# Talking-head attention block with group norm, depthwise convolution and residual

A Trainium2 kernel in raw Bass, and a series of changes to it. Each change is traced through the code, then its result is given.

The kernel processes 64 pairs of images; `rounds` runs pair 0, a `Fori` over the middle pairs and the last pair on every engine. SP loads `xs` and the residual `res` and stores the result. PE does the group sums, the q, k and v projections as three-term split products, the logits, the head mixing, the attention product and the output projection. ACT copies PSUM results out, takes the exponentials and starts the depthwise convolution, DVE does the statistics, the other convolution taps, the score reductions and the final sums, and Pool prepares `qmix`, `x_lo`, `mixw` and the residual bias. Hand-placed semaphores, most of whose thresholds grow with the pair index, order the engines' accesses to the shared SBUF buffers and to the four two-bank PSUM tensors.

## The inputs

The reference program's inputs, by name, type and shape:

~~~text
x: float32 [128, 384, 14, 14]
L0_conv_qw: float32 [256, 384]
L0_conv_qb: float32 [256]
L0_conv_q_s: float32 [256]
L0_conv_q_t: float32 [256]
L0_conv_kw: float32 [256, 384]
L0_conv_kb: float32 [256]
L0_conv_k_s: float32 [256]
L0_conv_k_t: float32 [256]
L0_conv_vw: float32 [1024, 384]
L0_conv_vb: float32 [1024]
L0_conv_v_s: float32 [1024]
L0_conv_v_t: float32 [1024]
L0_conv_lvw: float32 [1024, 3, 3]
L0_conv_lvb: float32 [1024]
L0_conv_lv_s: float32 [1024]
L0_conv_lv_t: float32 [1024]
L0_conv_th1w: float32 [8, 8]
L0_conv_th1b: float32 [8]
L0_conv_th2w: float32 [8, 8]
L0_conv_th2b: float32 [8]
L0_conv_ab: float32 [8, 196]
L0_conv_pw: float32 [384, 1024]
L0_conv_pb: float32 [384]
L0_conv_p_s: float32 [384]
L0_conv_p_t: float32 [384]
~~~

## The kernel

This version passes the check below.

~~~python
import numpy as np
import concourse.bass as bass
from concourse import mybir
from contextlib import ExitStack
BATCH, DIM, RES = 128, 384, 14
PIX = RES * RES
NH, KD, D = 8, 32, 128
DH = NH * D
GROUPS, GC = 32, DIM // 32
P = 128
PAIRS = BATCH // 2
CT = DIM // P
QT = NH * KD // P
VT = DH // P
COLS = 2 * PIX
HP = NH * RES
PITCH = RES + 1
HALF = RES // 2 * PITCH
HR = P // KD
VPAD = 32 * PITCH
ACC_ROWS = 2 * RES + 1
IMG = (RES + 1) * RES
ACC = ACC_ROWS * RES
WINDOW = (2 * RES - 1) * RES
BANK = 512
TAPS = [k for k in range(9) if k != 4]
SCALE = KD ** -0.5
EPS = 1e-5
NPAR = 3 * 12 + 3 * CT + 3 * VT + 9 * VT
def build(nc, A, out):
    f32, f32r = mybir.dt.float32, mybir.dt.float32r
    ALU, ACT = mybir.AluOpType, mybir.ActivationFunctionType
    MUL, ADD, SUB = ALU.mult, ALU.add, ALU.subtract
    with ExitStack() as ctx:
        def sb(name, shape, dt=f32):
            return ctx.enter_context(nc.sbuf_tensor(name, shape, dt))
        def sem(name):
            return ctx.enter_context(nc.semaphore(name))
        w_hi = sb("w_hi", [P, CT, 12 * P], f32r)
        w_lo = sb("w_lo", [P, CT, 12 * P], f32r)
        wp_hi = sb("wp_hi", [P, VT, DIM], f32r)
        wp_lo = sb("wp_lo", [P, VT, DIM], f32r)
        par = sb("par", [P, NPAR])
        th1 = sb("th1", [P, QT, NH])
        bias = sb("bias", [HP, WINDOW])
        kron2 = sb("kron2", [HP, NH, RES])
        ident = sb("ident", [P, P])
        g_sum = sb("g_sum", [P, CT, GROUPS])
        g_bc = sb("g_bc", [GROUPS, CT, P])
        small = sb("small", [HP, 2 * NH + RES + 1])
        abx = sb("abx", [HP, WINDOW])
        kron1 = sb("kron1", [HP, NH, RES])
        mhalf = sb("mhalf", [GROUPS, 2])
        xs = sb("xs", [P, CT, 2, PIX])
        bst = sb("bst", [P, 2 * CT, 6])
        mv = sb("mv", [P, 2 * CT, 2])
        mean_sq = sb("mean_sq", [P, 2 * CT])
        gs = sb("gs", [GROUPS, 2, 2])
        g_msq = sb("g_msq", [GROUPS, 2])
        g_var = sb("g_var", [GROUPS, 2])
        g_val = sb("g_val", [GROUPS, 2, 2])
        ab = sb("ab", [P, CT, 2, 2])
        x_hi = sb("x_hi", [P, CT, COLS], f32r)
        x_lo = sb("x_lo", [P, CT, COLS], f32r)
        q = sb("q", [P, QT, COLS])
        k = sb("k", [P, QT, COLS])
        qa = sb("qa", [P, 4 * RES * HP])
        probs = sb("probs", [P, 2, RES, 2 * HALF])
        nmax = sb("nmax", [HP, 2, RES])
        rowsum = sb("rowsum", [HP, 2, RES])
        rinv = sb("rinv", [HP, 2, RES])
        mixw = sb("mixw", [P, 2, RES, HP])
        vpad = sb("vpad", [P, VT, VPAD])
        vt = sb("vt", [P, 2, DH])
        acc = sb("acc", [P, VT, ACC])
        o_hi = sb("o_hi", [P, VT, COLS], f32r)
        o_lo = sb("o_lo", [P, VT, COLS], f32r)
        res = sb("res", [P, CT, COLS])
        psA = ctx.enter_context(nc.psum_tensor("psA", [P, 2, BANK], f32))
        psL = ctx.enter_context(nc.psum_tensor("psL", [P, 2, BANK], f32))
        psM = ctx.enter_context(nc.psum_tensor("psM", [P, 2, BANK], f32))
        psP = ctx.enter_context(nc.psum_tensor("psP", [P, 2, BANK], f32))
        qmix = qa[:, :].rearrange("p (k b m) -> p k b m", k=QT, b=2 * RES)
        attn = qa[0:HALF, :].rearrange("p (i j g n) -> p i j g n", i=2, j=2, g=NH)
        stage_w = qa[:, 0:CT * 12 * P].rearrange("p (k m) -> p k m", k=CT)
        stage_p = acc[:, :, :].rearrange("p c n -> p (c n)")[:, 0:VT * DIM].rearrange("p (k m) -> p k m", k=VT)
        at = [0]
        def part(n, groups):
            v = par[:, at[0]:at[0] + n * groups]
            at[0] += n * groups
            return v.rearrange("p (a c) -> p a c", a=groups) if groups > 1 else v
        qkv_b, qkv_s, qkv_t = part(12, 1), part(12, 1), part(12, 1)
        p_b, p_s, p_t = part(CT, 1), part(CT, 1), part(CT, 1)
        l_b, l_s, l_t = part(VT, 1), part(VT, 1), part(VT, 1)
        taps = part(9, VT)
        th1r, th2r = small[:, 0:NH], small[:, NH:2 * NH]
        delta, th1b = small[:, 2 * NH:2 * NH + RES], small[:, 2 * NH + RES:2 * NH + RES + 1]
        x_pairs = A["x"].rearrange("(t i) (k p) n -> t k p i n", i=2, p=P)
        o_pairs = out.rearrange("(t i) (k p) n -> t k p i n", i=2, p=P)
        s_w, s_wp, s_par = sem("s_w"), sem("s_wp"), sem("s_par")
        s_x, s_res = sem("s_x"), sem("s_res")
        s_store = sem("s_store")
        s_kron1, s_kron2, s_c = sem("s_kron1"), sem("s_kron2"), sem("s_c")
        s_whi, s_prep, s_zero, s_biasmm = sem("s_whi"), sem("s_prep"), sem("s_zero"), sem("s_biasmm")
        s_ready = sem("s_ready")
        s_v_mm, s_qk_mm, s_proj_mm = sem("s_v_mm"), sem("s_qk_mm"), sem("s_proj_mm")
        s_logit_mm, s_vt_mm, s_mix_mm, s_av_mm = sem("s_logit_mm"), sem("s_vt_mm"), sem("s_mix_mm"), sem("s_av_mm")
        s_gsum_mm, s_gbc_mm = sem("s_gsum_mm"), sem("s_gbc_mm")
        s_v_sb, s_conv0, s_qk_sb, s_exp = sem("s_v_sb"), sem("s_conv0"), sem("s_qk_sb"), sem("s_exp")
        s_xhi, s_vt_sb, s_mix_sb, s_relu = sem("s_xhi"), sem("s_vt_sb"), sem("s_mix_sb"), sem("s_relu")
        s_conv, s_score, s_rinv = sem("s_conv"), sem("s_score"), sem("s_rinv")
        s_out, s_add, s_olo = sem("s_out"), sem("s_add"), sem("s_olo")
        s_bst, s_mv, s_msq, s_stat = sem("s_bst"), sem("s_mv"), sem("s_msq"), sem("s_stat")
        s_gs, s_gmsq, s_gvar, s_gval, s_ab, s_xn = (sem(n) for n in ("s_gs", "s_gmsq", "s_gvar", "s_gval", "s_ab", "s_xn"))
        s_qmix, s_resb, s_rstd, s_xlo, s_mixw = sem("s_qmix"), sem("s_resb"), sem("s_rstd"), sem("s_xlo"), sem("s_mixw")
        block = ctx.enter_context(nc.Block())
        N_PAR_DMA = 9
        def keys(img, b):
            return probs[0:HP, img, b, :].rearrange("p (r w) -> p r w", w=PITCH)[:, :, 0:RES]
        def group(b):
            return b // 4
        def wait_alone(eng, semaphore, value):
            eng.wait_ge(semaphore, value)
            eng.nop(nofuse=True)
        def rounds(eng, step):
            step(0, True, False)
            with eng.Fori(1, PAIRS - 1) as t:
                step(t, False, False)
            step(PAIRS - 1, False, True)
        @block.sync
        def _(sp):
            sp.dma_start(stage_w, A["wqkv"].rearrange("(k p) m -> p k m", p=P)).then_inc(s_w, 16)
            for kt in range(CT):
                sp.dma_start(xs[:, kt, :, :], x_pairs[0, kt]).then_inc(s_x, 16)
            sp.dma_start(stage_p, A["wp"].rearrange("(k p) m -> p k m", p=P)).then_inc(s_wp, 16)
            sp.wait_ge(s_zero, 1)
            for dst, src in ((par[:, :], A["par"]), (th1[:, :, :], A["th1"]), (ident[:, :], A["ident"]),
                             (g_sum[:, :, :], A["g_sum"]), (g_bc[:, :, :], A["g_bc"]), (small[:, :], A["small"]),
                             (abx[:, :], A["abx"]),
                             (mixw[HP:HP + 1, 0, :, :], A["th2b"]), (mixw[HP:HP + 1, 1, :, :], A["th2b"])):
                sp.dma_start(dst, src).then_inc(s_par, 16)
            def residual(t):
                sp.wait_ge(s_store, 48 * (t - 1))
                for kt in range(CT):
                    sp.dma_start(res[:, kt, :].rearrange("p (i n) -> p i n", i=2),
                                 x_pairs[t - 1, kt]).then_inc(s_res, 16)
            def store(t):
                for kt in range(CT):
                    sp.wait_ge(s_out, 3 * (t - 1) + kt + 1)
                    sp.dma_start(o_pairs[t - 1, kt],
                                 res[:, kt, :].rearrange("p (i n) -> p i n", i=2)).then_inc(s_store, 16)
            def step(t, first, last):
                if not first:
                    residual(t)
                if not last:
                    sp.wait_ge(s_xhi, t + 1)
                    sp.wait_ge(s_xlo, t + 1)
                    for kt in range(CT):
                        sp.dma_start(xs[:, kt, :, :], x_pairs[t + 1, kt]).then_inc(s_x, 16)
                if not first:
                    store(t)
            rounds(sp, step)
            residual(PAIRS)
            store(PAIRS)
            sp.wait_ge(s_store, 48 * PAIRS)
        @block.tensor
        def _(pe):
            def split3(dst, terms, hi, lo, m0, rhi, rlo):
                for c in range(terms):
                    for n, (w, r) in enumerate(((lo, rhi), (hi, rlo), (hi, rhi))):
                        last = nc.tensor.matmul(dst, w[:, c, m0:m0 + P], r[:, c, :], start=(c == 0 and n == 0),
                                                stop=(c == terms - 1 and n == 2))
                return last
            def group_sums(p):
                pe.wait_ge(s_stat, p + 1)
                for kt in range(CT):
                    last = nc.tensor.matmul(psP[0:GROUPS, 1, 0:4], g_sum[:, kt, :],
                                            mv[:, 2 * kt:2 * kt + 2, :].rearrange("p i s -> p (i s)"),
                                            start=(kt == 0), stop=(kt == CT - 1))
                last.then_inc(s_gsum_mm, 1)
            def group_broadcast(p):
                pe.wait_ge(s_gval, p + 1)
                for kt in range(CT):
                    last = nc.tensor.matmul(psP[:, 1, 8 + 4 * kt:12 + 4 * kt], g_bc[:, kt, :],
                                            g_val[:, :, :].rearrange("p i s -> p (i s)"), start=True, stop=True)
                last.then_inc(s_gbc_mm, 1)
            def project(t):
                for m in range(CT):
                    if m == 0:
                        pe.wait_ge(s_relu, 8 * t)
                        pe.wait_ge(s_olo, 8 * t)
                        pe.wait_ge(s_out, 3 * (t - 1))
                    elif m == 1:
                        pe.wait_ge(s_ab, min(t + 1, PAIRS) if isinstance(t, int) else t + 1)
                    else:
                        pe.wait_ge(s_out, 3 * (t - 1) + 1)
                    split3(psP[:, m % 2, 0:COLS], VT, wp_hi, wp_lo, m * P, o_hi, o_lo).then_inc(s_proj_mm, 1)
            pe.wait_ge(s_kron1, 1)
            nc.tensor.matmul(psP[0:HP, 0, 0:WINDOW], kron1[:, :, :].rearrange("p g i -> p (g i)"), abx[:, :],
                             start=True, stop=True).then_inc(s_biasmm, 1)
            group_sums(0)
            group_broadcast(0)
            pe.wait_ge(s_prep, 2)
            def step(t, first, last):
                pe.wait_ge(s_xhi, t + 1)
                pe.wait_ge(s_xlo, t + 1)
                for m in range(VT):
                    if m >= 2:
                        pe.wait_ge(s_v_sb, VT * t + m - 1)
                    elif not first:
                        pe.wait_ge(s_add, 8 * t - 1 + m)
                    split3(psA[:, m % 2, 0:COLS], CT, w_hi, w_lo, (4 + m) * P, x_hi, x_lo).then_inc(s_v_mm, 1)
                for m in range(4):
                    if m >= 2:
                        pe.wait_ge(s_qk_sb, 4 * t + m - 1)
                    else:
                        pe.wait_ge(s_v_sb, VT * t + 7 + m)
                    split3(psA[:, m % 2, 0:COLS], CT, w_hi, w_lo, m * P, x_hi, x_lo).then_inc(s_qk_mm, 1)
                if not first:
                    project(t)
                if not last:
                    if not first:
                        pe.wait_ge(s_out, 3 * (t - 1) + 2)
                    group_sums(t + 1)
                pe.wait_ge(s_qk_sb, 4 * (t + 1))
                pe.wait_ge(s_qmix, 16 * (t + 1))
                for n in range(RES):
                    img, b0 = n // 7, 2 * (n % 7)
                    if n >= 2 or not first:
                        pe.wait_ge(s_score, 28 * t + 2 * n - 2)
                    for b in (b0, b0 + 1):
                        for kt in range(QT):
                            mm = nc.tensor.matmul(psL[0:HP, n % 2, (b - b0) * PIX:(b - b0 + 1) * PIX],
                                                  qmix[:, kt, img * RES + b, :], k[:, kt, img * PIX:(img + 1) * PIX],
                                                  start=(kt == 0), stop=(kt == QT - 1))
                    mm.then_inc(s_logit_mm, 1)
                    if n == 6 and not last:
                        group_broadcast(t + 1)
                for img in range(2):
                    use = 11 * img
                    def bank_free(use):
                        ago = use - 2
                        tt = t
                        if ago < 0:
                            if first:
                                return
                            ago, tt = ago + 22, t - 1
                        i, n = divmod(ago, 11)
                        if n < 4:
                            pe.wait_ge(s_vt_sb, 8 * tt + 4 * i + n + 1)
                        else:
                            pe.wait_ge(s_mix_sb, 14 * tt + 7 * i + n - 3)
                    for n in range(4):
                        jc, cg = divmod(n, 2)
                        bank_free(use)
                        for c in range(4):
                            at_ = PITCH + 1 + img * PITCH * PITCH + jc * (RES // 2) * PITCH
                            mm = nc.tensor.transpose(psM[0:HALF, use % 2, c * P:(c + 1) * P],
                                                     vpad[:, 4 * cg + c, at_:at_ + HALF], ident[:, :])
                        mm.then_inc(s_vt_mm, 1)
                        use += 1
                    for n in range(7):
                        bank_free(use)
                        pe.wait_ge(s_exp, 28 * t + 14 * img + 2 * n + 2)
                        pe.wait_ge(s_mixw, 8 * t + 4 * img + group(2 * n + 1) + 1)
                        bank = psM[0:HALF, use % 2, 0:4 * HP].rearrange("p (j g b i) -> p j g b i", j=2, g=NH, b=2)
                        for jc in range(2):
                            for b in range(2):
                                mm = nc.tensor.matmul(bank[:, jc, :, b, :],
                                                      probs[0:HP + 1, img, 2 * n + b, jc * HALF:(jc + 1) * HALF],
                                                      mixw[0:HP + 1, img, 2 * n + b, :].rearrange("p (g i) -> p g i", g=NH),
                                                      start=True, stop=True)
                        mm.then_inc(s_mix_mm, 1)
                        use += 1
                    pe.wait_ge(s_vt_sb, 8 * t + 4 * img + 4)
                    pe.wait_ge(s_mix_sb, 14 * t + 7 * img + 7)
                    for n in range(4):
                        u = 4 * img + n
                        if u < 2:
                            pe.wait_ge(s_qk_sb, 4 * t + 3 + u)
                        else:
                            pe.wait_ge(s_add, 8 * t + u - 1)
                        for e in range(2):
                            g = 2 * n + e
                            for jc in range(2):
                                mm = nc.tensor.matmul(psA[:, u % 2, e * PIX:(e + 1) * PIX],
                                                      vt[0:HALF, jc, g * D:(g + 1) * D], attn[:, img, jc, g, :],
                                                      start=(jc == 0), stop=(jc == 1))
                        mm.then_inc(s_av_mm, 1)
            rounds(pe, step)
            project(PAIRS)
        @block.scalar
        def _(act):
            act.wait_ge(s_w, 16)
            nc.scalar.copy(w_hi[:, :, :], stage_w).then_inc(s_whi, 1)
            act.wait_ge(s_wp, 16)
            nc.scalar.copy(wp_hi[:, :, :], stage_p).then_inc(s_whi, 1)
            def x_high(p):
                act.wait_ge(s_xn, 6 * (p + 1))
                nc.scalar.copy(x_hi[:, :, :], xs[:, :, :, :].rearrange("p k i n -> p k (i n)")).then_inc(s_xhi, 1)
            x_high(0)
            def conv_centre(t, c):
                act.wait_ge(s_v_sb, VT * t + c + 1)
                src = vpad[:, c, PITCH + 1:PITCH + 1 + ACC_ROWS * PITCH].rearrange("p (r w) -> p r w", w=PITCH)
                nc.scalar.activation(acc[:, c, :].rearrange("p (r w) -> p r w", w=RES), src[:, :, 0:RES],
                                     ACT.Identity, bias=l_t[:, c:c + 1], scale=taps[:, c, 4:5]).then_inc(s_conv0, 1)
            def relu(t, img, n):
                act.wait_ge(s_add, 8 * t + 4 * img + n + 1)
                nc.scalar.activation(o_hi[:, 2 * n:2 * n + 2, img * PIX:(img + 1) * PIX],
                                     acc[:, 2 * n:2 * n + 2, img * IMG:img * IMG + PIX], ACT.Relu).then_inc(s_relu, 1)
            act.wait_ge(s_ready, 1)
            def step(t, first, last):
                if not first:
                    act.wait_ge(s_vt_mm, 8 * t)
                    act.wait_ge(s_conv, 64 * t)
                    act.wait_ge(s_olo, 8 * t)
                else:
                    act.wait_ge(s_prep, 2)
                for m in range(VT):
                    act.wait_ge(s_v_mm, VT * t + m + 1)
                    at_ = PITCH + 1
                    dst = vpad[:, m, at_:at_ + 2 * PITCH * PITCH].rearrange("p (i r w) -> p i r w", i=2, w=PITCH)
                    nc.scalar.activation(dst[:, :, 0:RES, 0:RES],
                                         psA[:, m % 2, 0:COLS].rearrange("p (i r w) -> p i r w", i=2, w=RES),
                                         ACT.Identity, bias=qkv_t[:, 4 + m:5 + m],
                                         scale=qkv_s[:, 4 + m:5 + m]).then_inc(s_v_sb, 1)
                    if m:
                        conv_centre(t, m - 1)
                conv_centre(t, VT - 1)
                for m in range(4):
                    act.wait_ge(s_qk_mm, 4 * t + m + 1)
                    if m == 0 and not first:
                        act.wait_ge(s_qmix, 16 * t)
                    if m == 2 and not first:
                        act.wait_ge(s_logit_mm, 14 * t)
                    dst = (q if m < 2 else k)[:, m % 2, :]
                    nc.scalar.activation(dst, psA[:, m % 2, 0:COLS], ACT.Identity, bias=qkv_t[:, m:m + 1],
                                         scale=qkv_s[:, m:m + 1]).then_inc(s_qk_sb, 1)
                if not first:
                    act.wait_ge(s_rinv, 2 * t)
                for n in range(2 * RES):
                    img, b = divmod(n, RES)
                    act.wait_ge(s_score, 28 * t + n + 1)
                    row = keys(img, b)
                    nc.scalar.activation(row, row, ACT.Exp,
                                         bias=nmax[:, img, b:b + 1], scale=-1.0,
                                         accum_out=rowsum[:, img, b:b + 1]).then_inc(s_exp, 1)
                if not last:
                    act.wait_ge(s_qk_mm, 4 * (t + 1))
                    x_high(t + 1)
                for img in range(2):
                    for n in range(4):
                        jc, cg = divmod(n, 2)
                        act.wait_ge(s_vt_mm, 8 * t + 4 * img + n + 1)
                        if n == 0 and (img or not first):
                            act.wait_ge(s_av_mm, 8 * t + 4 * img)
                        nc.scalar.copy(vt[0:HALF, jc, cg * BANK:(cg + 1) * BANK],
                                       psM[0:HALF, (11 * img + n) % 2, :]).then_inc(s_vt_sb, 1)
                    for n in range(7):
                        act.wait_ge(s_mix_mm, 14 * t + 7 * img + n + 1)
                        src = psM[0:HALF, (11 * img + 4 + n) % 2, 0:4 * HP].rearrange("p (j g m) -> p j g m", j=2, g=NH)
                        nc.scalar.copy(attn[:, img, :, :, 2 * n * RES:(2 * n + 2) * RES], src).then_inc(s_mix_sb, 1)
                    if img == 0 and not first:
                        act.wait_ge(s_proj_mm, 3 * t)
                    for n in range(4):
                        relu(t, img, n)
            rounds(act, step)
        @block.vector
        def _(dve):
            nc.vector.memset(mixw[:, :, :, :], 0.0).then_inc(s_zero, 1)
            nc.vector.memset(probs[:, :, :, :], 1.0)
            nc.vector.memset(vpad[:, :, :], 0.0)
            nc.vector.memset(mhalf[:, :], -0.5)
            dve.wait_ge(s_par, 16 * N_PAR_DMA)
            for dst, src, signal in ((kron2, th2r, s_kron2), (kron1, th1r, s_kron1)):
                nc.vector.tensor_tensor(dst[:, :, :], src.unsqueeze(2).broadcast_to([HP, NH, RES]),
                                        delta.unsqueeze(1).broadcast_to([HP, NH, RES]), MUL).then_inc(signal, 1)
            nc.vector.tensor_tensor(qkv_b, qkv_b, qkv_s, MUL)
            nc.vector.tensor_tensor(p_b, p_b, p_s, MUL)
            nc.vector.tensor_tensor(l_b, l_b, l_s, MUL)
            nc.vector.tensor_tensor(taps, taps, l_s.unsqueeze(2).broadcast_to([P, VT, 9]), MUL).then_inc(s_c, 1)
            dve.wait_ge(s_c, 1)
            nc.vector.tensor_tensor(qkv_t, qkv_t, qkv_b, ADD)
            nc.vector.tensor_tensor(p_t, p_t, p_b, ADD)
            nc.vector.tensor_tensor(l_t, l_t, l_b, ADD).then_inc(s_ready, 1)
            def stats(p):
                dve.wait_ge(s_x, 48 * (p + 1))
                for n in range(2 * CT):
                    nc.vector.bn_stats(bst[:, n, :], xs[:, n // 2, n % 2, :]).then_inc(s_bst, 1)
                wait_alone(dve, s_bst, 6 * (p + 1))
                for n in range(2 * CT):
                    nc.vector.bn_aggr(mv[:, n, :], bst[:, n, :]).then_inc(s_mv, 1)
                dve.wait_ge(s_mv, 6 * (p + 1))
                nc.vector.tensor_tensor(mean_sq[:, :], mv[:, :, 0], mv[:, :, 0], MUL).then_inc(s_msq, 1)
                dve.wait_ge(s_msq, p + 1)
                nc.vector.tensor_tensor(mv[:, :, 1], mv[:, :, 1], mean_sq[:, :], ADD).then_inc(s_stat, 1)
            def group_variance(p):
                dve.wait_ge(s_gsum_mm, p + 1)
                nc.vector.tensor_copy(gs[:, :, :].rearrange("p i s -> p (i s)"), psP[0:GROUPS, 1, 0:4]).then_inc(s_gs, 1)
                dve.wait_ge(s_gs, p + 1)
                nc.vector.tensor_tensor(g_msq[:, :], gs[:, :, 0], gs[:, :, 0], MUL).then_inc(s_gmsq, 1)
                dve.wait_ge(s_gmsq, p + 1)
                nc.vector.scalar_tensor_tensor(g_var[:, :], gs[:, :, 1], EPS, g_msq[:, :], ADD, SUB).then_inc(s_gvar, 1)
            def group_values(p):
                dve.wait_ge(s_rstd, p + 1)
                nc.vector.scalar_tensor_tensor(g_val[:, :, 1], gs[:, :, 0], -1.0, g_val[:, :, 0], MUL, MUL).then_inc(s_gval, 1)
            def channel_values(p):
                dve.wait_ge(s_gbc_mm, p + 1)
                nc.vector.tensor_copy(ab[:, :, :, :].rearrange("p k i s -> p (k i s)"), psP[:, 1, 8:20]).then_inc(s_ab, 1)
            def normalise(p, n):
                kt, i = divmod(n, 2)
                dve.wait_ge(s_ab, p + 1)
                nc.vector.tensor_scalar(xs[:, kt, i, :], xs[:, kt, i, :], ab[:, kt, i, 0:1], ab[:, kt, i, 1:2],
                                        MUL, ADD).then_inc(s_xn, 1)
            stats(0)
            group_variance(0)
            group_values(0)
            channel_values(0)
            for n in range(6):
                normalise(0, n)
            dve.wait_ge(s_whi, 1)
            nc.vector.tensor_tensor(w_lo[:, :, :], stage_w, w_hi[:, :, :].bitcast(f32), SUB).then_inc(s_prep, 1)
            dve.wait_ge(s_whi, 2)
            nc.vector.tensor_tensor(wp_lo[:, :, :], stage_p, wp_hi[:, :, :].bitcast(f32), SUB).then_inc(s_prep, 1)
            dve.wait_ge(s_biasmm, 1)
            nc.vector.tensor_scalar(bias[:, :], psP[0:HP, 0, 0:WINDOW], th1b, None, ADD).then_inc(s_ready, 1)
            def conv(t, first, c0, n):
                tap, e = divmod(n, 2)
                c = c0 + e
                if tap == 0:
                    dve.wait_ge(s_conv0, VT * t + c + 1)
                else:
                    dve.wait_ge(s_conv, 64 * t + 8 * c0 + 2 * (tap - 1) + e + 1)
                dy, dx = divmod(TAPS[tap], 3)
                at_ = dy * PITCH + dx
                src = vpad[:, c, at_:at_ + ACC_ROWS * PITCH].rearrange("p (r w) -> p r w", w=PITCH)[:, :, 0:RES]
                a = acc[:, c, :].rearrange("p (r w) -> p r w", w=RES)
                nc.vector.scalar_tensor_tensor(a, src, taps[:, c, TAPS[tap]:TAPS[tap] + 1], a, MUL, ADD).then_inc(s_conv, 1)
            def project_out(t, m):
                dve.wait_ge(s_resb, 3 * (t - 1) + m + 1)
                dve.wait_ge(s_proj_mm, 3 * (t - 1) + m + 1)
                nc.vector.scalar_tensor_tensor(res[:, m, :], psP[:, m % 2, 0:COLS], p_s[:, m:m + 1], res[:, m, :],
                                               MUL, ADD).then_inc(s_out, 1)
            def step(t, first, last):
                todo = iter([(c, n) for c in range(0, VT, 2) for n in range(16)])
                def convs(count):
                    for _ in range(count):
                        nxt = next(todo, None)
                        if nxt:
                            conv(t, first, *nxt)
                convs(32)
                if not last:
                    stats(t + 1)
                if not first:
                    project_out(t, 0)
                convs(8)
                if not first:
                    project_out(t, 1)
                convs(5)
                if not first:
                    project_out(t, 2)
                if first:
                    dve.wait_ge(s_ready, 2)
                if not first:
                    dve.wait_ge(s_mix_mm, 14 * t)
                for n in range(RES):
                    wait_alone(dve, s_logit_mm, 14 * t + n + 1)
                    for r in (2 * n, 2 * n + 1):
                        img, b = divmod(r, RES)
                        at_ = (RES - 1 - b) * RES
                        nc.vector.tensor_tensor_reduce(
                            out=keys(img, b),
                            in0=psL[0:HP, n % 2, (r % 2) * PIX:(r % 2 + 1) * PIX].rearrange("p (r w) -> p r w", w=RES),
                            in1=bias[:, at_:at_ + PIX].rearrange("p (r w) -> p r w", w=RES), scale=-1.0, scalar=3.4028234e38, op0=ADD, op1=ALU.min,
                            accum_out=nmax[:, img, b:b + 1]).then_inc(s_score, 1)
                    if n == 0 and not last:
                        group_variance(t + 1)
                    elif n == 3 and not last:
                        group_values(t + 1)
                    elif n == 8 and not last:
                        channel_values(t + 1)
                    elif n == 9:
                        dve.wait_ge(s_exp, 28 * t + 14)
                        if not first:
                            dve.wait_ge(s_mixw, 8 * t)
                        nc.vector.reciprocal(rinv[:, 0, :], rowsum[:, 0, :]).then_inc(s_rinv, 1)
                    if n >= 10 and not last:
                        normalise(t + 1, n - 10)
                    convs(1)
                if not last:
                    normalise(t + 1, 4)
                    normalise(t + 1, 5)
                dve.wait_ge(s_exp, 28 * t + 28)
                nc.vector.reciprocal(rinv[:, 1, :], rowsum[:, 1, :]).then_inc(s_rinv, 1)
                convs(64)
                if not first:
                    dve.wait_ge(s_proj_mm, 3 * t)
                def low(img, n):
                    dve.wait_ge(s_relu, 8 * t + 4 * img + n + 1)
                    a = acc[:, 2 * n:2 * n + 2, img * IMG:img * IMG + PIX]
                    sl = (slice(None), slice(2 * n, 2 * n + 2), slice(img * PIX, (img + 1) * PIX))
                    nc.vector.scalar_tensor_tensor(o_lo[sl], a, 0.0, o_hi[sl].bitcast(f32), ALU.max, SUB).then_inc(s_olo, 1)
                for img in range(2):
                    for n in range(4):
                        dve.wait_ge(s_conv, 64 * t + 16 * (n + 1))
                        dve.wait_ge(s_av_mm, 8 * t + 4 * img + n + 1)
                        a = acc[:, 2 * n:2 * n + 2, img * IMG:img * IMG + PIX]
                        nc.vector.tensor_tensor(a, psA[:, n % 2, 0:COLS].rearrange("p (c n) -> p c n", c=2), a,
                                                ADD).then_inc(s_add, 1)
                        if n:
                            low(img, n - 1)
                    low(img, 3)
            rounds(dve, step)
            for m in range(CT):
                project_out(PAIRS, m)
        @block.gpsimd
        def _(pool):
            pool.wait_ge(s_ready, 1)
            def rstd(p):
                pool.wait_ge(s_gvar, p + 1)
                nc.gpsimd.tensor_tensor(g_val[:, :, 0], g_var[:, :], mhalf[:, :], ALU.pow).then_inc(s_rstd, 1)
            def x_low(p):
                pool.wait_ge(s_xhi, p + 1)
                nc.gpsimd.tensor_tensor(x_lo[:, :, :], xs[:, :, :, :].rearrange("p k i n -> p k (i n)"),
                                        x_hi[:, :, :].bitcast(f32), SUB).then_inc(s_xlo, 1)
            def residual_bias(t):
                wait_alone(pool, s_res, 48 * t)
                for m in range(CT):
                    nc.gpsimd.tensor_scalar(res[:, m, :], res[:, m, :], p_t[:, m:m + 1], 1.0, ADD, MUL).then_inc(s_resb, 1)
            def mixing_weights(t, first, img):
                if not first:
                    pool.wait_ge(s_mix_mm, 14 * (t - 1) + 7 * (img + 1))
                pool.wait_ge(s_rinv, 2 * t + img + 1)
                for b0 in range(0, RES, 4):
                    nb = min(4, RES - b0)
                    k2 = kron2[:, :, :].rearrange("p g i -> p (g i)").unsqueeze(1).broadcast_to([HP, nb, HP])
                    nc.gpsimd.tensor_tensor(mixw[0:HP, img, b0:b0 + nb, :], k2,
                                            rinv[:, img, b0:b0 + nb].unsqueeze(2).broadcast_to([HP, nb, HP]),
                                            MUL).then_inc(s_mixw, 1)
            rstd(0)
            x_low(0)
            pool.wait_ge(s_prep, 1)
            def step(t, first, last):
                if not first:
                    residual_bias(t)
                    pool.wait_ge(s_av_mm, 8 * t)
                for kt in range(QT):
                    wait_alone(pool, s_qk_sb, 4 * t + kt + 1)
                    for g in range(NH):
                        nc.gpsimd.tensor_scalar(qmix[:, kt, :, g * RES:(g + 1) * RES],
                                                q[:, kt, :].rearrange("p (b i) -> p b i", i=RES),
                                                th1[:, kt, g:g + 1], SCALE, MUL, MUL).then_inc(s_qmix, 1)
                if not last:
                    rstd(t + 1)
                mixing_weights(t, first, 0)
                if not last:
                    pool.wait_ge(s_qk_mm, 4 * (t + 1))
                    x_low(t + 1)
                mixing_weights(t, first, 1)
            rounds(pool, step)
            residual_bias(PAIRS)
def kernel(**inputs):
    import concourse.bacc as bacc
    from concourse.bass_utils import run_bass_kernel_spmd
    a = {n.replace("L0_conv_", ""): np.asarray(v) for n, v in inputs.items()}
    def tiles(v):
        return v.reshape(-1, P).T
    def triple(f):
        return np.concatenate([tiles(a[f("q")]), tiles(a[f("k")]), tiles(a[f("v")])], axis=1)
    eye = np.eye(P, dtype=np.float32)
    c = np.arange(DIM)
    member = (c[:, None] // GC == np.arange(GROUPS)[None, :]).astype(np.float32)
    rows = np.abs(np.arange(2 * RES - 1) - (RES - 1))[None, :, None] * RES
    offs = rows + np.abs(np.arange(RES)[:, None, None] - np.arange(RES)[None, None, :])
    arrays = {
        "x": a["x"].reshape(BATCH, DIM, PIX),
        "wqkv": np.concatenate([a["qw"], a["kw"], a["vw"]], axis=0).T,
        "wp": a["pw"].T,
        "par": np.concatenate([triple(lambda n: n + "b"), triple(lambda n: n + "_s"), triple(lambda n: n + "_t"),
                               tiles(a["pb"]), tiles(a["p_s"]), tiles(a["p_t"]),
                               tiles(a["lvb"]), tiles(a["lv_s"]), tiles(a["lv_t"]),
                               a["lvw"].reshape(VT, P, 9).transpose(1, 0, 2).reshape(P, VT * 9)], axis=1),
        "th1": np.repeat(a["th1w"].T.reshape(QT, HR, NH), KD, axis=1).transpose(1, 0, 2),
        "ident": eye,
        "g_sum": (member * np.float32(1.0 / GC)).reshape(CT, P, GROUPS).transpose(1, 0, 2),
        "g_bc": member.reshape(CT, P, GROUPS).transpose(2, 0, 1),
        "small": np.concatenate([np.repeat(a["th1w"].T, RES, axis=0), np.repeat(a["th2w"].T, RES, axis=0),
                                 np.tile(np.eye(RES, dtype=np.float32), (NH, 1)),
                                 np.repeat(a["th1b"], RES)[:, None]], axis=1),
        "abx": a["ab"][:, offs].reshape(HP, WINDOW),
        "th2b": np.tile(np.repeat(a["th2b"], RES), RES).reshape(1, RES, HP),
    }
    nc = bacc.Bacc("TRN2", target_bir_lowering=False, num_devices=1, dynamic_dma_scratch_size=1024)
    feeds, aps = {}, {}
    for name, v in arrays.items():
        v = np.ascontiguousarray(v)
        feeds[f"in_{name}"] = v
        aps[name] = nc.dram_tensor(f"in_{name}", v.shape, mybir.dt.from_np(v.dtype), kind="ExternalInput").ap()
    out = nc.dram_tensor("out", (BATCH, DIM, PIX), mybir.dt.float32, kind="ExternalOutput").ap()
    build(nc, aps, out)
    r = run_bass_kernel_spmd(nc, [feeds], core_ids=[0])
    return r.results[0]["out"].reshape(BATCH, DIM, RES, RES)
~~~

## The check

Each version is built for the chip and then run in the instruction-level simulator with its race detector on. The run must end, and the outputs must be finite and agree with the reference within bounds. A version can fail by a data race (a PSUM bank conflict among them), a semaphore race, a deadlock, NaN or inf, wrong values, a read of memory that it has not written, or a refusal by the build. The simulator fills memory that was never written with NaN and refuses most reads of bytes that still belong to an earlier tile.

## Change 1, to the kernel above

~~~diff
--- before.py
+++ after.py
@@ -200,7 +200,6 @@
                              start=True, stop=True).then_inc(s_biasmm, 1)
             group_sums(0)
             group_broadcast(0)
-            pe.wait_ge(s_prep, 2)
             def step(t, first, last):
                 pe.wait_ge(s_xhi, t + 1)
                 pe.wait_ge(s_xlo, t + 1)
~~~

The change removes the tensor engine's wait for `s_prep` to reach 2, which stood between `group_broadcast(0)` and its first `step`. Two things are to be checked: whether `w_lo` is completely written before the first `split3` into `psA` reads it, and whether `wp_lo` is completely written before `project` first reads it.

`w_lo` is written by one DVE instruction, `nc.vector.tensor_tensor(w_lo[:, :, :], stage_w, ...)`, which follows the six `normalise(0, n)` and gives `s_prep` its first increment. The first `split3` of `step(0, True, False)` starts with the pair `(lo, rhi)`, so its first matmul reads `w_lo`. With `m` 0 and `first` true, PE waits only for `s_xhi` 1 and `s_xlo` 1. ACT raises `s_xhi` once `s_xn` is 6, and Pool raises `s_xlo` after that; neither chain passes through the `w_lo` subtraction. That subtraction covers 4608 elements per partition, about 4.8 µs at one per cycle, against about 3.7 µs for the 1176-element passes of ACT and Pool, port contention aside.

`wp_lo` is first read by `project` in the step of pair 1. By then PE has passed `pe.wait_ge(s_v_sb, VT * t + m - 1)` for pair 0, whose increments ACT makes behind `act.wait_ge(s_prep, 2)`, so `wp_lo` is complete.

That chain covers `w_lo` only from `m` 2 on. The matmuls of `m` 0 run before it and read `w_lo` bytes not yet written.

Verdict: it reads memory that it has not written, or goes out of bounds.

Result: the version read memory that it had not written, or went out of bounds.

~~~text
RuntimeError: Attempt to read data for sbuf tensor w_lo (id: 7) accessed memory that's uninitialized
~~~

## Change 2, to the kernel above

~~~diff
--- before.py
+++ after.py
@@ -162,7 +162,6 @@
             rounds(sp, step)
             residual(PAIRS)
             store(PAIRS)
-            sp.wait_ge(s_store, 48 * PAIRS)
         @block.tensor
         def _(pe):
             def split3(dst, terms, hi, lo, m0, rhi, rlo):
~~~

The change removes the sync engine's closing wait for `s_store` to reach `48 * PAIRS`, after `store(PAIRS)`. Two things are to be checked: whether the three DMAs of `store(PAIRS)` have landed in `out` before the run ends, and whether `res` and `s_store` stay valid until those DMAs have finished with them.

`store(PAIRS)` issues three DMAs from `res` to `o_pairs`, each with `.then_inc(s_store, 16)`. `PAIRS` is 64, so the first 63 stores bring `s_store` to 3024 and the last three DMAs bring it to 3040, 3056 and 3072. The waits on `s_store` that remain are those in `residual`, and the largest, for `t` 64, is `48 * (t - 1)` = 3024. SP has nothing after its third `dma_start`. A DMA's data is known to have landed only when its full increment has arrived, and no engine waits for 3040 or more, so the last pair's rows of `out` are not ordered before the end.

`res` keeps its contents: no load follows `residual(PAIRS)`, and each store waits on `s_out` for DVE's final write of its slice.

`s_store` is different. PE ends with `project(PAIRS)`, DVE with `project_out(PAIRS, m)`, Pool with `residual_bias(PAIRS)`, and none of them, nor ACT, waits on it. Its last three increments arrive unordered with the end of the program, which is a semaphore race.

Verdict: it fails with a semaphore race.

Result: the version failed with a semaphore race.

~~~text
SemaphoreRace: The program ends on core 0 but no engine of the core is ordered after these semaphore increments. Wait for each on core 0 before the program ends (a plain Pool drain also waits for Pool's own DMAs):
  semaphore $105 s_store: SP (I-147) (incremented it to 3040), SP (I-149) (incremented it to 3056), SP (I-151) (incremented it to 3072)
~~~

## Change 3, to the kernel above

~~~diff
--- before.py
+++ after.py
@@ -140,15 +140,15 @@
                              (mixw[HP:HP + 1, 0, :, :], A["th2b"]), (mixw[HP:HP + 1, 1, :, :], A["th2b"])):
                 sp.dma_start(dst, src).then_inc(s_par, 16)
             def residual(t):
-                sp.wait_ge(s_store, 48 * (t - 1))
                 for kt in range(CT):
                     sp.dma_start(res[:, kt, :].rearrange("p (i n) -> p i n", i=2),
                                  x_pairs[t - 1, kt]).then_inc(s_res, 16)
             def store(t):
                 for kt in range(CT):
-                    sp.wait_ge(s_out, 3 * (t - 1) + kt + 1)
+                    sp.wait_ge(s_out, 3 * (t - 1) + kt + 2)
                     sp.dma_start(o_pairs[t - 1, kt],
                                  res[:, kt, :].rearrange("p (i n) -> p i n", i=2)).then_inc(s_store, 16)
+                wait_alone(sp, s_store, 48 * t)
             def step(t, first, last):
                 if not first:
                     residual(t)
@@ -162,7 +162,6 @@
             rounds(sp, step)
             residual(PAIRS)
             store(PAIRS)
-            sp.wait_ge(s_store, 48 * PAIRS)
         @block.tensor
         def _(pe):
             def split3(dst, terms, hi, lo, m0, rhi, rlo):
@@ -193,7 +192,7 @@
                     elif m == 1:
                         pe.wait_ge(s_ab, min(t + 1, PAIRS) if isinstance(t, int) else t + 1)
                     else:
-                        pe.wait_ge(s_out, 3 * (t - 1) + 1)
+                        pe.wait_ge(s_out, 3 * (t - 1) + 2)
                     split3(psP[:, m % 2, 0:COLS], VT, wp_hi, wp_lo, m * P, o_hi, o_lo).then_inc(s_proj_mm, 1)
             pe.wait_ge(s_kron1, 1)
             nc.tensor.matmul(psP[0:HP, 0, 0:WINDOW], kron1[:, :, :].rearrange("p g i -> p (g i)"), abx[:, :],
@@ -220,7 +219,7 @@
                     project(t)
                 if not last:
                     if not first:
-                        pe.wait_ge(s_out, 3 * (t - 1) + 2)
+                        pe.wait_ge(s_out, 3 * (t - 1) + 3)
                     group_sums(t + 1)
                 pe.wait_ge(s_qk_sb, 4 * (t + 1))
                 pe.wait_ge(s_qmix, 16 * (t + 1))
@@ -423,7 +422,7 @@
             dve.wait_ge(s_whi, 2)
             nc.vector.tensor_tensor(wp_lo[:, :, :], stage_p, wp_hi[:, :, :].bitcast(f32), SUB).then_inc(s_prep, 1)
             dve.wait_ge(s_biasmm, 1)
-            nc.vector.tensor_scalar(bias[:, :], psP[0:HP, 0, 0:WINDOW], th1b, None, ADD).then_inc(s_ready, 1)
+            nc.vector.tensor_scalar(bias[:, :], psP[0:HP, 0, 0:WINDOW], th1b, None, ADD).then_inc(s_out, 1)
             def conv(t, first, c0, n):
                 tap, e = divmod(n, 2)
                 c = c0 + e
@@ -460,7 +459,7 @@
                 if not first:
                     project_out(t, 2)
                 if first:
-                    dve.wait_ge(s_ready, 2)
+                    dve.wait_ge(s_out, 1)
                 if not first:
                     dve.wait_ge(s_mix_mm, 14 * t)
                 for n in range(RES):
~~~

The change moves the bias increment from `s_ready` to `s_out`, raises several `s_out` thresholds by one, and replaces the other `s_store` waits by one closing each `store`. Two things are to be checked: whether `project`'s unchanged `m == 0` wait leaves `psP` bank 0 already read before it is overwritten, and whether `store(t)` finishes reading `res` before `residual(t + 1)` writes it.

`project(t)` writes `psP` bank 0 at `m == 0`, and the earlier reader of that bank is `project_out(t - 1, 2)`. With the bias instruction counted, `s_out` stands at 3t - 2 after that read, while the unchanged wait asks for 3t - 3. The line above it decides: `pe.wait_ge(s_olo, 8 * t)` needs the eighth `low` of DVE's step t - 1, which DVE issues after `project_out(t - 1, 2)`. The PSUM page of the Trainium skill makes VectorE's queue strict FIFO, so the read is over. For `t` 1 the earlier reader is the bias instruction, ahead of `rounds` on the same queue. The other two PE thresholds, 3t - 1 and 3t, are the counts after `project_out(t, 0)` and `project_out(t, 1)`.

`store(t)` adds 3 * 16 = 48 to `s_store` and closes with `wait_alone(sp, s_store, 48 * t)`. SP reaches `residual(t + 1)` only behind that full count, so all reads of `res` are done. The call for `t` 64 waits for 3072 and covers the end. `s_ready` still reaches 1, all that ACT and Pool ask of it.

Verdict: it passes the check.

Result: the version passed the check.

## Change 4, to the kernel above

~~~diff
--- before.py
+++ after.py
@@ -119,9 +119,6 @@
             return probs[0:HP, img, b, :].rearrange("p (r w) -> p r w", w=PITCH)[:, :, 0:RES]
         def group(b):
             return b // 4
-        def wait_alone(eng, semaphore, value):
-            eng.wait_ge(semaphore, value)
-            eng.nop(nofuse=True)
         def rounds(eng, step):
             step(0, True, False)
             with eng.Fori(1, PAIRS - 1) as t:
@@ -387,8 +384,9 @@
                 dve.wait_ge(s_x, 48 * (p + 1))
                 for n in range(2 * CT):
                     nc.vector.bn_stats(bst[:, n, :], xs[:, n // 2, n % 2, :]).then_inc(s_bst, 1)
-                wait_alone(dve, s_bst, 6 * (p + 1))
                 for n in range(2 * CT):
+                    dve.wait_ge(s_bst, 6 * p + n + 1)
+                    dve.wait_ge(s_ready, 1)
                     nc.vector.bn_aggr(mv[:, n, :], bst[:, n, :]).then_inc(s_mv, 1)
                 dve.wait_ge(s_mv, 6 * (p + 1))
                 nc.vector.tensor_tensor(mean_sq[:, :], mv[:, :, 0], mv[:, :, 0], MUL).then_inc(s_msq, 1)
@@ -459,14 +457,13 @@
                 convs(5)
                 if not first:
                     project_out(t, 2)
-                if first:
-                    dve.wait_ge(s_ready, 2)
                 if not first:
                     dve.wait_ge(s_mix_mm, 14 * t)
                 for n in range(RES):
-                    wait_alone(dve, s_logit_mm, 14 * t + n + 1)
                     for r in (2 * n, 2 * n + 1):
                         img, b = divmod(r, RES)
+                        dve.wait_ge(s_logit_mm, 14 * t + n + 1)
+                        dve.wait_ge(s_ready, 2)
                         at_ = (RES - 1 - b) * RES
                         nc.vector.tensor_tensor_reduce(
                             out=keys(img, b),
@@ -524,8 +521,9 @@
                 nc.gpsimd.tensor_tensor(x_lo[:, :, :], xs[:, :, :, :].rearrange("p k i n -> p k (i n)"),
                                         x_hi[:, :, :].bitcast(f32), SUB).then_inc(s_xlo, 1)
             def residual_bias(t):
-                wait_alone(pool, s_res, 48 * t)
+                pool.wait_ge(s_res, 48 * t)
                 for m in range(CT):
+                    pool.wait_ge(s_ready, 1)
                     nc.gpsimd.tensor_scalar(res[:, m, :], res[:, m, :], p_t[:, m:m + 1], 1.0, ADD, MUL).then_inc(s_resb, 1)
             def mixing_weights(t, first, img):
                 if not first:
@@ -545,8 +543,9 @@
                     residual_bias(t)
                     pool.wait_ge(s_av_mm, 8 * t)
                 for kt in range(QT):
-                    wait_alone(pool, s_qk_sb, 4 * t + kt + 1)
+                    pool.wait_ge(s_qk_sb, 4 * t + kt + 1)
                     for g in range(NH):
+                        pool.wait_ge(s_par, 16 * N_PAR_DMA)
                         nc.gpsimd.tensor_scalar(qmix[:, kt, :, g * RES:(g + 1) * RES],
                                                 q[:, kt, :].rearrange("p (b i) -> p b i", i=RES),
                                                 th1[:, kt, g:g + 1], SCALE, MUL, MUL).then_inc(s_qmix, 1)
~~~

The change deletes `wait_alone` with its `nop`, and puts plain waits, including added ones on `s_ready` and `s_par`, before the instructions it guarded. Two things are to be checked: whether each `bn_aggr` is ordered after the `bn_stats` that writes its `bst` slice, and whether every `tensor_tensor_reduce` and `qmix` write remains ordered after the producers of its inputs.

`stats(p)` issues six `bn_stats`, each adding one to `s_bst`, so slice `n` of pair `p` accounts for increment 6p + n + 1. `dve.wait_ge(s_bst, 6 * p + n + 1)` stands before the `bn_aggr` that reads that slice, and orders it. The `dve.wait_ge(s_ready, 1)` beside it cannot block: the `l_t` addition that satisfies it precedes `stats(0)` in DVE's program.

A `tensor_tensor_reduce` reads `psL` and `bias`. PE adds one to `s_logit_mm` per `n`, on the last matmul of both rows, 14 per step, and the wait for 14t + n + 1 stands before each of the two reductions. `s_ready` reaches 2 with the bias instruction, which DVE issues before `rounds`, so that wait is met in every step.

A `qmix` write reads `q[:, kt, :]`, finished by ACT's `s_qk_sb` increment 4t + kt + 1, and `th1`, one of nine `s_par` loads. Pool waits for the first before the loop over `g`, and for 144 before each write. In `residual_bias` the `s_res` wait still precedes all three writes.

Verdict: it passes the check.

Result: the version passed the check.

## Change 5, to the kernel above

~~~diff
--- before.py
+++ after.py
@@ -140,7 +140,6 @@
                              (mixw[HP:HP + 1, 0, :, :], A["th2b"]), (mixw[HP:HP + 1, 1, :, :], A["th2b"])):
                 sp.dma_start(dst, src).then_inc(s_par, 16)
             def residual(t):
-                sp.wait_ge(s_store, 48 * (t - 1))
                 for kt in range(CT):
                     sp.dma_start(res[:, kt, :].rearrange("p (i n) -> p i n", i=2),
                                  x_pairs[t - 1, kt]).then_inc(s_res, 16)
~~~

The change removes the wait on `s_store` at the head of `residual`, so its loads into `res` are issued without it. Two things are to be checked: whether the DMAs of `store(t - 1)` have finished reading `res` before `residual(t)` writes it, and whether any remaining wait or the sync queue's order makes those loads follow those stores.

Every DMA of `store(t - 1)` and `residual(t)` is an `sp.dma_start`, the stores first. Store `kt` reads `res[:, kt, :]` and load `kt` writes that same slice. Both sides of each have 128 partitions as their slowest dimension, so each DMA is split over 16 engines, with the same eight partitions on the same engine. For every partition the read and the later write therefore share one ring.

No wait on `s_store` is left before `sp.wait_ge(s_store, 48 * PAIRS)`, so the queue's order has to serve. The DMA page of the Trainium skill states that within one queue of one engine descriptors start in order, and that when a later one completes, an earlier one has finished reading, though not writing. The hazard here is a write after a read, so the finished reading is what counts; the stores' unfinished writes go to `out`, which no load touches.

DVE's own writes of `res` precede too, because SP passes the `s_out` waits of `store(t - 1)` before issuing `residual(t)`. The closing wait for 3072 still covers all 192 stores.

Verdict: it passes the check.

Result: the version passed the check.

## Change 6, on top of change 3

~~~diff
--- before.py
+++ after.py
@@ -188,7 +188,7 @@
                     if m == 0:
                         pe.wait_ge(s_relu, 8 * t)
                         pe.wait_ge(s_olo, 8 * t)
-                        pe.wait_ge(s_out, 3 * (t - 1))
+                        pe.wait_ge(s_out, 3 * (t - 1) + 1)
                     elif m == 1:
                         pe.wait_ge(s_ab, min(t + 1, PAIRS) if isinstance(t, int) else t + 1)
                     else:
@@ -219,7 +219,7 @@
                     project(t)
                 if not last:
                     if not first:
-                        pe.wait_ge(s_out, 3 * (t - 1) + 3)
+                        pe.wait_ge(s_out, 3 * (t - 1) + 2)
                     group_sums(t + 1)
                 pe.wait_ge(s_qk_sb, 4 * (t + 1))
                 pe.wait_ge(s_qmix, 16 * (t + 1))
~~~

The change raises `project`'s `m == 0` threshold on `s_out` by one and lowers by one the threshold ahead of `group_sums(t + 1)`. Two things are to be checked: whether `project_out(t, 1)` has read `psP` bank 1 before `group_sums(t + 1)` writes there, and whether the raised threshold is reached by increments that do not depend on `project(t)`.

`project_out(t, 1)` reads `psP[:, m % 2, 0:COLS]` with `m` 1, which is bank 1 on all partitions. `group_sums(t + 1)` writes `psP[0:GROUPS, 1, 0:4]`, the same bank on partitions 0 to 31. `s_out` counts the bias instruction first, so it stands at 3 * (t - 1) + 2 after `project_out(t, 0)`. The lowered wait asks for exactly that, and the `m == 2` wait of `project(t)` has already passed it. The wait inside `group_sums`, on `s_stat`, is met by `stats(t + 1)`, which DVE issues before `project_out(t, 0)`. DVE still has `convs(8)` to do before `project_out(t, 1)`, whose own `s_proj_mm` threshold is met by the `m` 1 product, ahead of `group_sums`.

From pair 1 to pair 62, PE therefore writes bank 1 with nothing ordering it against DVE's read. The two engines can meet in one bank and quadrant, and columns 0 to 3 of the projection can be overwritten unread.

The raised threshold, 3 * (t - 1) + 1, is the bias increment plus three from each earlier pair. None depends on `project(t)`, so that place holds.

Verdict: it fails with a data race.

Result: the version failed with a data race.

~~~text
PsumBankConflict: PSUM bank conflict (core 0): DVE READ(psP) and the earlier PE WRITE(psP) both use PSUM bank 7, partitions 0-31, and nothing orders them: the earlier instruction is PE instruction #480 and engine DVE is only synchronized with PE instructions through #453. Two engines may not access one 2048-byte PSUM bank within the same 32-partition quadrant at the same time, reads included and whether or not their bytes overlap (here partitions 0-31 on PE and 0-127 on DVE): the bank is one single-ported RAM per partition and the hardware does not arbitrate. On trn2 the NEFF runs to completion and NRT reports TRAINIUM_NC_ERROR_TYPE_PSUM_COLLISION (NRT_EXEC_COMPLETED_WITH_ERR, code 1004), a colliding read can return corrupted data and a colliding Activation or DVE write is mostly dropped; measured for every pairing of a PE write, an Activation read or write and a DVE read or write in one block, clean across quadrants and across banks. Order the two with a semaphore wait, or put them on different banks. (neuron-cc's scheduler fences such pairs, in a pass concourse does not run; Tile serializes the accesses to each PSUM bank.)
[cut]
~~~
